# A change to a kernel

A Trainium2 kernel in raw Bass. Each change is traced through the code before it is run; then its result is given, and at the end why.

## The inputs

From the reference program:

~~~python
kernel_name = 'mk_decoder_preln_d1_seqx_r4_de07c7'
~~~

The reference program's inputs, by name, type and shape:

~~~text
x: float32 [8, 512, 256]
ctx_1024: float32 [8, 512, 256]
L0_attn_Wq: float32 [256, 256]
L0_attn_Wk: float32 [256, 256]
L0_attn_Wv: float32 [256, 256]
L0_attn_Wo: float32 [256, 256]
L0_ffn_w_gate: int32 [768, 256]
L0_ffn_w_up: int32 [768, 256]
L0_ffn_w_down: int32 [256, 768]
~~~

## The kernel

This version passes the check below. Parts that the changes do not touch are left out, as marked.

~~~python
import concourse.bass as bass
from concourse import mybir
from contextlib import ExitStack
def decoder_kernel(nc, x, ctx, wq, wk, wv, wo, w_gate, w_up, w_down, ramp, fill, masks, parts_dram, out):
    f32, bf16, f32r, i32 = mybir.dt.float32, mybir.dt.bfloat16, mybir.dt.float32r, mybir.dt.int32
    ALU, ACT, AX = mybir.AluOpType, mybir.ActivationFunctionType, mybir.AxisListType
    B, T, D = x.shape
    HD = 16
    NH = D // HD
    HID = w_gate.shape[1]
    NT = T // 128
    KC = D // 128
    NHID = HID // 128
    NG = 4
    GH = NH // NG
    HH = NH // 2
    ROWS = [(0, 0, 0, 3), (48, 0, 1, 2), (80, 0, 2, 1)]
    R_MAX = HD * 6 + 3
    R_ALL = R_MAX + 3
    S, X = 0, 1
    QS, KS, KX, QX = 0, 1, 2, 3
# ... lines 22 to 24 left out
    LAST = B - 1
# ... lines 26 to 33 left out
    EXPS = [sum(len(chunks(u, kt)) for kt in range(NT)) for u in (S, X)]
# ... lines 35 to 39 left out
    def is_at(t, value):
        return isinstance(t, int) and t == value
# ... lines 42 to 47 left out
    def exp_no(u, t, g, c):
        return NG * EXPS[S] * self_before(u, t) + NG * EXPS[X] * cross_before(u, t) + EXPS[u] * g + c
    def max_no(u, t, g, i):
        return GH * NT * job(u, t, g) + i
    SPLIT_PLACE = {(QS, 0): 0, (KS, 0): 1, (QS, 1): 2, (KS, 1): 3, (KX, 0): 4, (QX, 0): 5, (QX, 1): 6, (KX, 1): 7}
    def part_place(w, part):
        return part if w in (QS, QX) else 2 - part
    def split_no(w, m, t):
        place = SPLIT_PLACE[w, m]
# ... lines 57 to 63 stand in the diff
        (X, 2): [("v0", "v1"), ("mt", "ot"), ("kx0", ""), ("", "")],
        (X, 3): [("qx0", ""), ("mt", "ot"), ("qx1", ""), ("kx1", "")],
        (S, 0): [("", ""), ("mt", "ot"), ("", ""), ("", "")],
        (S, 1): [("", "yt0"), ("mt yt1", "ot"), ("gu0", "gu1"), ("gu2", "gu3")],
        (S, 2): [("gu4", "gu5"), ("mt", "ot"), ("dn0", "dn1"), ("gu6", "gu7")],
        (S, 3): [("gu8", "gu9"), ("mt", "ot"), ("gu10", "gu11"), ("", "dn2 dn3")],
        (FIRST, 0): [("", ""), ("mt", ""), ("", ""), ("", "")],
# ... lines 71 to 80 stand in the diff
    def side_bank(u, g, name):
        if name[:2] in ("mt", "ot"):
            return ALL.index((u, g, name)) % 2
        return [n for _, _, n in ALL].index(name) % 2
    def kind_no(name):
        kind = name.rstrip("0123456789")
        return kind, int(name[len(kind):] or 0)
    def sequence(u, name, t):
        kind, _ = kind_no(name)
# ... lines 90 to 93 left out
        return {"xt": t + 2, "qs": t + 2, "ks": t + 2, "v": t + 2, "at": t + 1, "wo": t + 1, "kx": t + 1, "qx": t + 1,
                "yt": t - 2, "gu": t - 2, "dn": t - 2}.get(kind, t)
    def present(u, t, g, name):
        kind, _ = kind_no(name)
        if not isinstance(t, int):
# ... lines 99 to 121 stand in the diff
        if u == S:
            return (S, 1, 0) if is_at(t, 0) else (X, t - 1, 0)
        return (X, LAST, 0) if is_at(t, LAST - 1) else (S, t + 2, 0)
    def prev_job(u, t, g):
        if g:
            return u, t, g - 1
        if u == S:
            return (S, 0, NG - 1) if is_at(t, 1) else (X, t - 2, NG - 1)
        return (X, LAST - 1, NG - 1) if is_at(t, LAST) else (S, t + 1, NG - 1)
    def max_job(u, t, g):
        if g < 2:
# ... lines 133 to 139 stand in the diff
            return es.enter_context(nc.sbuf_tensor(name, shape, dt))
        def sem(name):
            return es.enter_context(nc.semaphore(name))
        LQ = [sb("lq_self", [128, NH, T], bf16), sb("lq_cross", [128, NH, T], bf16)]
        LK = [sb("lk_self", [128, NH, T], bf16), sb("lk_cross", [128, NH, T], bf16)]
        V = [sb("v_self", [128, NT, NH, 2 * HD]), sb("v_cross", [128, NT, NH, 2 * HD])]
        P = [sb(f"probs{i}", [128, GH, T]) for i in range(2)]
        x_in = sb("x_in", [128, NT, D])
        ctx_in = sb("ctx_in", [128, NT, D])
        x1 = sb("x1", [128, NT, D])
# ... lines 150 to 157 left out
        parts = [sb(f"parts{i}", [128, 3, T], bf16) for i in range(2)]
        rest = [sb(f"rest{i}", [128, T]) for i in range(2)]
# ... lines 160 to 177 left out
        Wq, Wk, Wv = ([sb(f"w{n}_{a}", [128, KC, D], f32r) for a in ("hi", "lo")] for n in "qkv")
        Wg, Wu = ([sb(f"w{n}_{a}", [128, KC, HID], f32r) for a in ("hi", "lo")] for n in "gu")
        Wd = [sb(f"wd_{a}", [128, NHID, D], f32r) for a in ("hi", "lo")]
        wq_in, wk_in, wv_in = att[:, 0:KC, :], att[:, KC:2 * KC, :], x2[:, 0:KC, :]
        wg_in = P[0][:, :, :].rearrange("p h t -> p (h t)").bitcast(i32)[:, 0:KC * HID].rearrange("p (c n) -> p c n", c=KC)
        wu_in = P[1][:, :, :].rearrange("p h t -> p (h t)").bitcast(i32)[:, 0:KC * HID].rearrange("p (c n) -> p c n", c=KC)
        wd_in = [x1[:, :, :].bitcast(i32), x2[:, NT - (NHID - NT):NT, :].bitcast(i32)]
        score_ps = [es.enter_context(nc.psum_tensor(f"score_ps{i}", [128, 512], f32)) for i in range(RING)]
        max_ps = [es.enter_context(nc.psum_tensor(f"max_ps{i}", [128, 512], f32)) for i in range(MAX_RING)]
        pv_ps = es.enter_context(nc.psum_tensor("pv_ps", [128, 512], f32))
        side_ps = [es.enter_context(nc.psum_tensor(f"side{i}", [128, 512], f32)) for i in range(2)]
        s_const, s_w, s_wi, s_x, s_ctx, s_out = (sem(n) for n in ("const_in", "w_in", "wi_in", "x_in", "ctx_in", "out"))
# ... lines 190 to 193 left out
        s_set, s_ident, s_whi, s_w_set = sem("set"), sem("identity"), sem("w_hi"), sem("w_set")
        s_low, s_low_ps = sem("low_parts"), sem("low_ps")
        s_max_ps, s_max = sem("max_ps"), sem("max_taken")
        s_mpart, s_mt_ps, s_mt = sem("max_parts"), sem("mt_ps"), sem("mt_taken")
        s_score, s_exp, s_pv, s_pvout = sem("score_ps"), sem("exp"), sem("pv_ps"), sem("pv_taken")
        s_ot_ps, s_rden, s_ot = sem("ot_ps"), sem("rden"), sem("ot_taken")
        s_sp_ps, s_hi, s_rest, s_mid, s_lo = (sem(n) for n in ("split_ps", "part_hi", "part_rest", "part_mid", "part_lo"))
# ... lines 201 to 204 left out
        s_att_ps, s_att, s_wo_ps, s_x1, s_x2 = (sem(n) for n in ("attT_ps", "attT_taken", "wo_ps", "x1", "x2"))
# ... lines 206 to 211 left out
        def wait_apart(engine, semaphore, value):
            engine.wait_ge(semaphore, value)
            engine.sem_inc(s_carry, 1)
        @block.sync
        def _(sp):
            def load_x(t):
                if not is_at(t, 0):
                    wait_apart(sp, s_ln[0], NT * t)
                sp.dma_start(x_in[:, :, :], x[t, :, :].rearrange("(c p) d -> p c d", p=128)).then_inc(s_x, 16)
            def load_x_again(t):
                if is_at(t, 0):
                    wait_apart(sp, s_w_set, 7)
                else:
                    wait_apart(sp, s_moved, t)
                    wait_apart(sp, s_ln[1], NT * t)
                sp.dma_start(x1[:, :, :], x[t, :, :].rearrange("(c p) d -> p c d", p=128)).then_inc(s_again, 16)
            def load_ctx(t):
                if not is_at(t, 0):
                    wait_apart(sp, s_sp_ps, split_no(KX, 1, t - 1) + 1)
                    wait_apart(sp, s_vx, t)
                sp.dma_start(ctx_in[:, :, :], ctx[t, :, :].rearrange("(c p) d -> p c d", p=128)).then_inc(s_ctx, 16)
            def split(w, m, t):
                n = split_no(w, m, t)
                sp.wait_ge(s_lo, n + 1)
# ... lines 236 to 243 stand in the diff
                    sp.dma_start(to[row:row + HD * n_parts, HH * m:HH * m + HH, :],
                                 parts_dram[w, m, first:first + n_parts, :, :].rearrange("a (d h) c -> (a d) h c", h=HH)
                                 ).then_inc(s_rows[u][m], 16)
            def store(t):
                sp.wait_ge(s_y, NT * (t + 2))
                sp.dma_start(out[t, :, :].rearrange("(c p) d -> p c d", p=128), result(t)[:, :, :]).then_inc(s_out, 16)
            load_x(0)
            for to, w in ((wq_in, wq), (wk_in, wk), (wv_in, wv), (Wo[:, :, :], wo)):
                sp.dma_start(to, w.rearrange("(c p) n -> p c n", p=128)).then_inc(s_w, 16)
            sp.dma_start(maskb[:, :, :], masks[:, 0:2, :]).then_inc(s_const, 16)
            sp.dma_start(identb[:, :], masks[:, 2, :]).then_inc(s_const, 16)
            for u in (S, X):
                sp.dma_start(LQ[u][R_MAX - 3:R_MAX, :, :], fill).then_inc(s_const, 16)
                sp.dma_start(LK[u][R_MAX:R_ALL, :, :], fill).then_inc(s_const, 16)
                sp.dma_start(LK[u][R_MAX - 3:R_MAX, :, :], ramp[u, :, :, :]).then_inc(s_const, 16)
            load_ctx(0)
            sp.dma_start(wg_in, w_gate.rearrange("(c p) n -> p c n", p=128)).then_inc(s_wi, 16)
            sp.dma_start(wu_in, w_up.rearrange("(c p) n -> p c n", p=128)).then_inc(s_wi, 16)
            sp.dma_start(wd_in[0], w_down[0:128 * NT, :].rearrange("(c p) n -> p c n", p=128)).then_inc(s_wi, 16)
            sp.dma_start(wd_in[1], w_down[128 * NT:HID, :].rearrange("(c p) n -> p c n", p=128)).then_inc(s_wi, 16)
# ... lines 264 to 292 left out
            sp.wait_ge(s_out, 16 * (B + 1))
        @block.gpsimd
        def _(pool):
# ... lines 296 to 302 left out
            def norm(i, t):
                wait_apart(pool, s_aggr[i], NT * (t + 1))
                nc.gpsimd.tensor_scalar(var_eps[:, :], mv[:, :, 1], EPS, None, ALU.add).then_inc(s_vare[i], 1)
                pool.wait_ge(s_vare[i], t + 1)
                nc.gpsimd.tensor_tensor(rstd[:, :], var_eps[:, :], mhalf[:, :], ALU.pow).then_inc(s_rstd[i], 1)
            def max_parts(u, t, g):
                j, b = job(u, t, g), g % 2
                left = mxr[b]
                wait_apart(pool, s_max, max_no(u, t, g, GH * NT - 1) + 1)
                nc.gpsimd.tensor_copy(mxp[b][:, :, 0, :], mx[b][:, :, :]).then_inc(s_mpart, 1)
                pool.wait_ge(s_mpart, 5 * j + 1)
                nc.gpsimd.tensor_tensor(left[:, 0, :, :], mx[b][:, :, :], mxp[b][:, :, 0, :], ALU.subtract).then_inc(s_mpart, 1)
                wait_apart(pool, s_mpart, 5 * j + 2)
                nc.gpsimd.tensor_copy(mxp[b][:, :, 1, :], left[:, 0, :, :]).then_inc(s_mpart, 1)
                pool.wait_ge(s_mpart, 5 * j + 3)
                nc.gpsimd.tensor_tensor(left[:, 1, :, :], left[:, 0, :, :], mxp[b][:, :, 1, :], ALU.subtract).then_inc(s_mpart, 1)
                wait_apart(pool, s_mpart, 5 * j + 4)
# ... lines 320 to 327 stand in the diff
                if not is_at(t, 0):
                    pool.wait_ge(s_pv, NT * job(X, t - 1, NG))
                wait_apart(pool, s_ctx, 16 * (t + 1))
                nc.gpsimd.tensor_copy(V[X][:, :, :, 0:HD].rearrange("p c (m h) d -> p (c m) h d", m=2),
                                      ctx_in[:, :, :].rearrange("p c (m d h) -> p (c m) h d", m=2, d=HD)).then_inc(s_vx, 1)
            def move_x1(t):
                wait_apart(pool, s_x1, 2 * (t + 1))
                wait_apart(pool, s_out, 16 * (t + 1))
                nc.gpsimd.tensor_copy(x2[:, :, :], x1[:, :, :]).then_inc(s_moved, 1)
            def hidden_low(t, k):
                pool.wait_ge(s_hhi, 2 * NHID * t + k + 1)
                nc.gpsimd.tensor_tensor(hid[1][:, k % NHID, :], hid32[k % 2], hid[0][:, k % NHID, :].bitcast(f32),
                                        ALU.subtract).then_inc(s_hlo, 1)
            def side_work(name, t):
                kind, m = kind_no(name)
                if kind in ("qs", "ks", "kx", "qx"):
                    split({"qs": QS, "ks": KS, "kx": KX, "qx": QX}[kind], m, t)
                elif kind == "gu":
                    hidden_low(t, m)
            def attention(u, t):
                for g in range(NG):
                    for kt in range(NT):
                        for end in range(2):
                            for name, _ in beside(u, t, g, kt, end, back=1):
                                side_work(name, sequence(u, name, t))
                        if (u, g, kt) == (X, 0, 0) and not (isinstance(t, int) and t >= LAST - 1):
# ... lines 354 to 360 stand in the diff
                        if (u, g, kt) == (S, 2, 0) and not (isinstance(t, int) and t <= 1):
                            v_cross(t - 1)
                        if (u, g, kt) == (S, 0, 2) and is_at(t, 0):
                            v_cross(0)
                        if (u, g, kt) == (S, 1, 1) and is_at(t, 0):
                            norm(0, 1)
                    ahead = max_job(u, t, g)
                    if ahead:
                        max_parts(*ahead)
                for name, _ in beside(u, t, NG - 1, NT - 1, 1):
                    side_work(name, sequence(u, name, t))
# ... lines 372 to 379 stand in the diff
            for n, name in enumerate(AFTER_FIRST):
                side_work(name, sequence(X, name, -1))
                if n == 5:
                    max_parts(S, 1, 0)
                    norm(1, 0)
            max_parts(S, 1, 1)
            attention(S, 1)
            with pool.Fori(0, LAST - 1) as t:
# ... lines 388 to 396 stand in the diff
            attention(X, LAST)
            norm(2, LAST)
            for name in AFTER_FINAL:
                side_work(name, LAST)
        @block.tensor
        def _(pe):
# ... lines 403 to 411 left out
            def transpose4(src, m, at, sem_to, free):
                ps = side_ps[at]
                side_banks[at].take(free)
                for c in range(NT):
                    last = nc.tensor.transpose(ps[:, 128 * c:128 * c + 128], src[:, c, 128 * m:128 * m + 128], ident[:, :])
                last.then_inc(sem_to, 1)
            def passes(to, a, b, where_a, where_b, k, n, terms):
                for i, (x, y) in enumerate(terms):
                    last = nc.tensor.matmul(to, a[x][where_a], b[y][where_b], start=k == i == 0, stop=k == n - 1 and i == len(terms) - 1)
# ... lines 421 to 426 left out
            def project(w_sb, m, t, at, sem_to, free):
                side_banks[at].take(free)
                pe.wait_ge(s_xt, KC * (t + 1))
                for k in range(KC):
                    last = passes(side_ps[at][:, :], w_sb, aT, (slice(None), k, slice(128 * m, 128 * m + 128)),
                                        (slice(None), k, slice(None)), k, KC, ALL_TERMS)
                last.then_inc(sem_to, 1)
            def values(half, t, at):
                side_banks[at].take((s_v, 2 * t + half + 1))
                for c in range(2):
                    r = 2 * half + c
                    for k in range(KC):
                        last = passes(side_ps[at][:, 256 * c:256 * c + 256], aT, Wv,
                                            (slice(None), k, slice(128 * r, 128 * r + 128)), (slice(None), k, slice(None)), k, KC, ALL_TERMS)
                last.then_inc(s_v_ps, 1)
            def out_projection(half, t, at):
                ps = side_ps[at]
                side_banks[at].take((s_x1, 2 * t + half + 1))
                pe.wait_ge(s_att, KC * (t + 1))
                for c in range(2):
                    r = 2 * half + c
                    for k in range(KC):
                        last = nc.tensor.matmul(ps[:, 256 * c:256 * c + 256], oT[:, k, 128 * r:128 * r + 128],
                                                Wo[:, k, :], start=k == 0, stop=k == KC - 1)
                last.then_inc(s_wo_ps, 1)
            def max_transposes(u, t, g, at):
                j = job(u, t, g)
                side_banks[at].take((s_mt, j + 1))
                pe.wait_ge(s_mpart, 5 * j + 5)
                for c in range(NT):
                    last = nc.tensor.transpose(side_ps[at][:, :].bitcast(bf16)[0:3 * GH, 128 * c:128 * c + 128],
                                               mxp[g % 2][:, c, :, :].rearrange("p a h -> p (a h)"), identb[:, :])
                last.then_inc(s_mt_ps, 1)
            def out_transposes(u, t, g, at):
# ... lines 461 to 463 left out
                for c in range(NT):
                    last = nc.tensor.transpose(side_ps[at][:, 128 * c:128 * c + 128], pv_sb[:, 128 * c:128 * c + 128], ident[:, :])
                last.then_inc(s_ot_ps, 1)
            def gate_up(t, k, at, low_parts):
                half, i = k // NHID, k % NHID
                side_banks[at].take((s_hid, 2 * NHID * t + k + 1))
                pe.wait_ge(s_yt, KC * (t + 1))
                for j, w_sb in enumerate((Wg, Wu)):
                    for k in range(KC):
                        last = passes(side_ps[at][:, 256 * j:256 * j + 256], w_sb, aT,
                                            (slice(None), k, slice(128 * i, 128 * i + 128)),
                                            (slice(None), k, slice(256 * half, 256 * half + 256)), k, KC, GATE_UP[low_parts])
                last.then_inc(s_gu_ps, 1)
            def down(t, r, at, low_parts):
                side_banks[at].take((s_y, NT * (t + 1) + r + 1))
                pe.wait_ge(s_hlo, NHID * (2 * t + 2 + r // 2 + 1))
                for k in range(NHID):
                    last = passes(side_ps[at][:, 0:256], hid, Wd, (slice(None), k, slice(128 * (r % 2), 128 * (r % 2) + 128)),
                                        (slice(None), k, slice(None)), k, NHID, DOWN[low_parts])
                last.then_inc(s_dn_ps, 1)
            def side_work(u, t, g, name, tt, low_parts=True):
                (kind, m), at = kind_no(name), side_bank(u, g, name)
                if kind == "mt":
                    max_transposes(*next_job(u, t, g), at)
                elif kind == "ot":
                    out_transposes(*prev_job(u, t, g), at)
                elif kind == "xt":
                    pe.wait_ge(s_ln[0], NT * (tt + 1))
                    transpose4(ln, m, at, s_xt_ps, (s_xt, KC * tt + m + 1))
                elif kind == "yt":
                    pe.wait_ge(s_ln[2], NT * (tt + 1))
                    transpose4(ln, m, at, s_yt_ps, (s_yt, KC * tt + m + 1))
                elif kind in ("qs", "ks"):
                    w = QS if kind == "qs" else KS
                    project(Wq if w == QS else Wk, m, tt, at, s_sp_ps, (s_rest, split_no(w, m, tt) + 1))
                elif kind == "kx":
                    pe.wait_ge(s_ctx, 16 * (tt + 1))
                    transpose4(ctx_in, m, at, s_sp_ps, (s_rest, split_no(KX, m, tt) + 1))
                elif kind == "qx":
                    pe.wait_ge(s_ln[1], NT * (tt + 1))
                    transpose4(ln, m, at, s_sp_ps, (s_rest, split_no(QX, m, tt) + 1))
                elif kind == "at":
                    pe.wait_ge(s_ot, job(S, tt, NG - 1) + 1)
                    transpose4(att, m, at, s_att_ps, (s_att, KC * tt + m + 1))
                elif kind == "wo":
                    out_projection(m, tt, at)
                elif kind == "v":
                    values(m, tt, at)
                elif kind == "gu":
                    gate_up(tt, m, at, low_parts)
                else:
                    down(tt, m, at, low_parts)
            def max_product(u, t, g, i):
                n, b = max_no(u, t, g, i), max_bank(g, i)
                h, r = GH * g + i // NT, i % NT
                if i == 0 and g % 2 == 0:
                    pe.wait_ge(s_rows[u][g // 2], 16 * 6 * (t + 1))
                max_banks[b].take((s_max, n + 1))
                keys = 128 * (r + 1) if u == S else T
                last = nc.tensor.matmul(max_ps[b][:, 0:keys], LQ[u][0:R_MAX, h, 128 * r:128 * r + 128],
                                        LK[u][0:R_MAX, h, 0:keys], start=True, stop=u == X)
                if u == S:
                    last = nc.tensor.matmul(max_ps[b][:, keys - 128:keys], identb[:, :], maskb[:, 0, :],
                                            start=False, stop=True)
                last.then_inc(s_max_ps, 1)
            def scores(u, t, g, kt, c, heads):
                b, wd = score_bank(u, g, c), width(u, kt)
                score_banks[b].take((s_exp, exp_no(u, t, g, c) + 1))
                for i, hh in enumerate(heads):
                    h = GH * g + hh
                    last = nc.tensor.matmul(score_ps[b][:, wd * i:wd * i + wd], LK[u][0:R_ALL, h, 128 * kt:128 * kt + 128],
                                            LQ[u][0:R_ALL, h, T - wd:T], start=True, stop=u == X)
                    if u == S:
                        last = nc.tensor.matmul(score_ps[b][:, wd * i:wd * i + 128], identb[:, :], maskb[:, 1, :],
                                                start=False, stop=True)
                last.then_inc(s_score, 1)
            def weigh(u, t, g, kt):
                if kt == 0:
                    pv_bank.take((s_pvout, job(u, t, g) + 1))
                pe.wait_ge(s_exp, exp_no(u, t, g, sum(len(chunks(u, k)) for k in range(kt + 1)) - 1) + 1)
                wd = width(u, kt)
                for hh in range(GH):
                    last = nc.tensor.matmul(pv_ps[32 * hh:32 * hh + 32, T - wd:T], V[u][:, kt, GH * g + hh, :],
                                            P[kt % 2][:, hh, 0:wd], start=kt == 0, stop=kt == NT - 1)
                last.then_inc(s_pv, 1)
            def attention(u, t, trailing, low_parts=True):
                for g in range(NG):
                    pe.wait_ge(s_mrow[g % 2], 48 * (NG // 2 * (self_before(u, t) + cross_before(u, t)) + g // 2 + 1))
# ... lines 552 to 575 left out
            def loop_entry(t):
# ... lines 577 to 581 left out
                for c in range(EXPS[S] - RING, EXPS[S]):
                    score_banks[score_bank(S, NG - 1, c)].free = (s_exp, exp_no(S, t + 1, NG - 1, c) + 1)
            pe.wait_ge(s_ident, 2)
            pe.wait_ge(s_const, 16 * 8)
# ... lines 586 to 593 stand in the diff
                    max_product(S, 0, g, i)
                if g == 0:
                    max_transposes(S, 0, 0, 0)
            trailing = attention(S, 0, None)
            weigh(*trailing)
            out_transposes(S, 0, NG - 1, 0)
# ... lines 600 to 609 left out
            pe.wait_ge(s_ot, job(S, 1, NG - 2) + 1)
            pe.wait_ge(s_mt, job(X, 0, 0) + 1)
            pe.wait_ge(s_w_set, 7)
# ... lines 613 to 622 left out
            with pe.Fori(0, LAST - 1) as t:
                loop_entry(t)
                trailing = attention(X, t, (S, t + 1, NG - 1, NT - 1))
                both_ways(lambda low_parts: attention(S, t + 2, trailing, low_parts))
            loop_entry(LAST - 1)
# ... lines 628 to 644 stand in the diff
                for name in AFTER_FINAL:
                    side_work(S, LAST + 2, 0, name, LAST, low_parts)
            both_ways(final)
        @block.scalar
        def _(act):
            def max_rows(u, t, g, at):
                act.wait_ge(s_mt_ps, job(u, t, g) + 1)
                nc.scalar.copy(mT[g % 2][:, :], side_ps[at][:, :].bitcast(bf16)[0:3 * GH, 0:T]).then_inc(s_mt, 1)
            def max_rows_load(u, t, g):
                act.wait_ge(s_mt, job(u, t, g) + 1)
                for a in range(3):
                    act.dma_start(LQ[u][R_MAX + a:R_MAX + a + 1, GH * g:GH * g + GH, :],
                                  mT[g % 2][GH * a:GH * a + GH, :]).then_inc(s_mrow[g % 2], 16)
# ... lines 658 to 661 left out
            def high(w, m, t, at):
# ... lines 663 to 666 left out
                nc.scalar.activation(parts[b][:, part_place(w, 0), :], side_ps[at][:, :], ACT.Copy,
                                     scale=SCALE if w in (QS, QX) else 1.0).then_inc(s_hi, 1)
            def gate_tanh(t, k, at):
                act.wait_ge(s_gu_ps, 2 * NHID * t + k + 1)
                nc.scalar.activation(gate[k % 2], side_ps[at][:, 0:T // 2], ACT.Tanh, scale=W_SCALE / 2).then_inc(s_tanh, 1)
            def hidden_high(t, k):
                if k == NHID:
                    act.wait_ge(s_dn_ps, NT * t + 2)
                act.wait_ge(s_hid, 2 * NHID * t + k + 1)
                nc.scalar.copy(hid[0][:, k % NHID, :], hid32[k % 2]).then_inc(s_hhi, 1)
            def side_work(u, t, g, name, tt):
                (kind, m), at = kind_no(name), side_bank(u, g, name)
                if kind == "mt":
                    max_rows(*next_job(u, t, g), at)
                elif kind == "xt":
                    act.wait_ge(s_xt_ps, KC * tt + m + 1)
                    nc.scalar.copy(aT[0][:, m, :], side_ps[at][:, :]).then_inc(s_xhi, 1)
                elif kind == "yt":
                    act.wait_ge(s_yt_ps, KC * tt + m + 1)
                    nc.scalar.copy(aT[0][:, m, :], side_ps[at][:, :]).then_inc(s_yhi, 1)
                elif kind in ("qs", "ks", "kx", "qx"):
                    high({"qs": QS, "ks": KS, "kx": KX, "qx": QX}[kind], m, tt, at)
                elif kind == "at":
                    if m == 0 and not is_at(tt, 0):
                        act.wait_ge(s_hlo, 2 * NHID * tt)
                    act.wait_ge(s_att_ps, KC * tt + m + 1)
                    nc.scalar.copy(oT[:, m, :], side_ps[at][:, :]).then_inc(s_att, 1)
                elif kind == "v":
                    act.wait_ge(s_v_ps, 2 * tt + m + 1)
                    nc.scalar.copy(V[S][:, 2 * m:2 * m + 2, :, 0:HD],
                                   side_ps[at][:, :].rearrange("p (c h d) -> p c h d", c=2, d=HD)).then_inc(s_v, 1)
                elif kind == "gu":
                    gate_tanh(tt, m, at)
            def side_work_after(u, t, g, name, tt):
                kind, m = kind_no(name)
                if kind == "mt":
                    max_rows_load(*next_job(u, t, g))
                elif kind == "gu":
                    hidden_high(tt, m)
            def attention(u, t, trailing):
                for g in range(NG):
                    for kt in range(NT):
# ... lines 709 to 712 left out
                        for end, cs in enumerate(halves(u, kt)):
                            for c, heads in cs:
                                act.wait_ge(s_score, exp_no(u, t, g, c) + 1)
# ... lines 716 to 727 left out
            def first_rows(u, t, g, at):
                max_rows(u, t, g, at)
                max_rows_load(u, t, g)
# ... lines 731 to 733 left out
            act.wait_ge(s_w_set, 5)
            trailing = attention(S, 0, None)
            pv_out(*trailing)
            for n, name in enumerate(AFTER_FIRST):
                side_work(X, -1, 0, name, sequence(X, name, -1))
                if n == 7:
                    first_rows(S, 1, 0, 0)
            attention(S, 1, None)
            with act.Fori(0, LAST - 1) as t:
                trailing = attention(X, t, (S, t + 1, NG - 1))
# ... lines 744 to 758 stand in the diff
                side_work(S, LAST + 2, 0, name, LAST)
                if n:
                    side_work_after(S, LAST + 2, 0, AFTER_FINAL[n - 1], LAST)
        @block.vector
        def _(dve):
            def norm(i, src, t, tiles=range(NT)):
                for c in tiles:
                    nc.vector.bn_stats(stats[:, c, :], src[:, c, :]).then_inc(s_stat[i], 1)
                if tiles[-1] == NT - 1:
                    for c in range(NT):
                        wait_apart(dve, s_stat[i], NT * t + c + 1)
                        nc.vector.bn_aggr(mv[:, c, :], stats[:, c, :]).then_inc(s_aggr[i], 1)
            def norm_end(i, src, t, tiles=range(NT)):
                if tiles[0] == 0:
                    dve.wait_ge(s_rstd[i], t + 1)
                for c in tiles:
                    rows, to = src[:, c, :], ln[:, c, :]
                    if i == 1:
                        rows, to = rows.rearrange("p (m h d) -> p m d h", m=2, d=HD), to.rearrange("p (m d h) -> p m d h", m=2, d=HD)
                    nc.vector.tensor_scalar(to, rows, mv[:, c, 0:1], rstd[:, c:c + 1], ALU.subtract, ALU.mult).then_inc(s_ln[i], 1)
            def take_max(u, t, g, i):
                keys = 128 * (i % NT + 1) if u == S else T
                dve.wait_ge(s_max_ps, max_no(u, t, g, i) + 1)
                nc.vector.tensor_reduce(mx[g % 2][:, i % NT, i // NT:i // NT + 1], max_ps[max_bank(g, i)][:, 0:keys], AX.X,
                                        ALU.max, negate=True).then_inc(s_max, 1)
            def low(m, t, at, sem_hi, sem_lo):
                dve.wait_ge(sem_hi, KC * t + m + 1)
                nc.vector.tensor_tensor(aT[1][:, m, :], side_ps[at][:, :], aT[0][:, m, :].bitcast(f32), ALU.subtract).then_inc(sem_lo, 1)
            def left_over(w, m, t, at):
                n, b = split_no(w, m, t), SPLIT_PLACE[w, m] % 2
# ... lines 789 to 794 stand in the diff
                src = side_ps[at][:, :].rearrange("p (c h e) -> p c h e", c=NT, h=GH)
                nc.vector.reciprocal(rden[g % 2][:, :, :], src[:, :, :, HD]).then_inc(s_rden, 1)
                dve.wait_ge(s_rden, j + 1)
                to = att[:, :, HD * GH * g:HD * GH * (g + 1)].rearrange("p c (h d) -> p c h d", d=HD)
                nc.vector.tensor_tensor(to, src[:, :, :, 0:HD], rden[g % 2][:, :, :].unsqueeze(3).broadcast_to([128, NT, GH, HD]),
                                        ALU.mult).then_inc(s_ot, 1)
            def add_wo(t, half, at):
# ... lines 802 to 804 left out
                nc.vector.tensor_tensor(rows, side_ps[at][:, :].rearrange("p (c d) -> p c d", c=2), rows, ALU.add).then_inc(s_x1, 1)
            def add_att(t):
                dve.wait_ge(s_ot, job(X, t, NG - 1) + 1)
# ... lines 808 to 810 left out
            def hidden(t, k, at):
                n = 2 * NHID * t + k
                dve.wait_ge(s_hlo, 2 * NHID + n - 1)
# ... lines 814 to 823 left out
            def side_work(u, t, g, name, tt):
                (kind, m), at = kind_no(name), side_bank(u, g, name)
                if kind == "ot":
                    head_outputs(*prev_job(u, t, g), at)
                elif kind in ("qs", "ks", "kx", "qx"):
                    left_over({"qs": QS, "ks": KS, "kx": KX, "qx": QX}[kind], m, tt, at)
                elif kind == "xt":
                    low(m, tt, at, s_xhi, s_xt)
                elif kind == "yt":
                    low(m, tt, at, s_yhi, s_yt)
                elif kind == "wo":
                    add_wo(tt, m, at)
                elif kind == "gu":
# ... lines 837 to 842 stand in the diff
                    if place == (X, 0, 0, 0):
                        dve.wait_ge(s_x, 16 * (t + 3))
                        norm(0, x_in, t + 2, low_rows)
                    elif place == (X, 0, 0, 1):
                        norm(0, x_in, t + 2, high_rows)
                    elif place == (X, 0, 1, 1):
                        dve.wait_ge(s_hlo, 2 * NHID * (t + 1))
# ... lines 850 to 856 stand in the diff
                    elif place == (X, 1, 3, 1):
                        norm(1, x1, t + 1, high_rows)
                    elif place == (X, 2, 0, 1):
                        norm_end(1, x1, t + 1, low_rows)
                    elif place == (X, 2, 1, 0):
                        norm_end(1, x1, t + 1, high_rows)
                if u == S and not (isinstance(t, int) and t <= 1):
# ... lines 864 to 872 left out
                    elif place == (S, 1, 0, 0):
                        norm_end(2, result(t - 2), t - 2, high_rows)
                if u == S and is_at(t, 0):
                    if place == (S, 1, 0, 1):
                        dve.wait_ge(s_x, 16 * 2)
# ... lines 878 to 884 stand in the diff
                        dve.wait_ge(s_low, 3)
                        nc.vector.tensor_reduce(low_max[:, 3:4], low_max[:, 0:3], AX.X, ALU.max).then_inc(s_low, 1)
            def cross_out(t):
                add_att(t)
# ... lines 889 to 904 left out
            def split_weights(n, w_in, w_sb, k0, k1):
                nc.vector.tensor_copy(w_sb[0][:, k0:k1, :], w_in).then_inc(s_whi, 1)
                dve.wait_ge(s_whi, n + 1)
                nc.vector.tensor_tensor(w_sb[1][:, k0:k1, :], w_in, w_sb[0][:, k0:k1, :].bitcast(f32),
                                        ALU.subtract).then_inc(s_w_set, 1)
            dve.sem_inc(s_y, NT)
# ... lines 911 to 927 stand in the diff
            attention(S, 0)
            head_outputs(S, 0, NG - 1, 0)
            dve.wait_ge(s_low_ps, 1)
            nc.vector.tensor_reduce(low_any[:, :], side_ps[1][0:1, 0:128], AX.X, ALU.max).then_inc(s_low, 1)
            dve.wait_ge(s_low, 5)
            nc.vector.tensor_scalar(low_flag[:, :], low_any[:, :], 0.0, None, ALU.not_equal).then_inc(s_low, 1)
            for n, name in enumerate(AFTER_FIRST):
# ... lines 935 to 939 left out
                if name == "wo1":
                    dve.wait_ge(s_x1, 2)
                    norm(1, x1, 0)
            attention(S, 1)
            with dve.Fori(0, LAST - 1) as t:
                attention(X, t)
                attention(S, t + 2)
# ... lines 947 to 960 stand in the diff
            cross_out(LAST)
            dve.wait_ge(s_hlo, 2 * NHID * B)
            norm_end(2, x1, LAST)
            for name in AFTER_FINAL:
                side_work(S, LAST + 2, 0, name, LAST)
def kernel(**inputs):
# ... lines 967 to 972 left out
    B, T, D = a["x"].shape
    NH = 16
    def three_parts(v):
        parts = []
# ... lines 977 to 999 left out
    parts = nc.dram_tensor("parts_dram", (4, 2, 3, 128, T), mybir.dt.bfloat16, kind="Internal").ap()
# ... lines 1001 to 1004 left out
~~~

## The check

Each version is built for the chip and then run in the instruction-level simulator with its race detector on. The run must end, and the outputs must be finite and agree with the reference within bounds. A version can fail by a data race, a semaphore race, a deadlock, NaN or inf, wrong values, a read of memory that it has not written, or a refusal by the build. The simulator fills memory that was never written with NaN and refuses most reads of bytes that still belong to an earlier tile.

## Change 1, to the kernel above

~~~diff
--- before.py
+++ after.py
@@ -57,7 +57,7 @@
         if w in (QS, KS):
             return place if is_at(t, 0) else 8 * t - 4 + place
         return 8 * t + place if is_at(t, LAST) else 8 * t + 4 + place
-    FIRST, FINAL = "first", "final"
+    FIRST, NEXT, FINAL = "first", "next to last", "final"
     BESIDE = {
         (X, 0): [("", ""), ("mt", "ot"), ("", "xt0"), ("xt1", "qs0")],
         (X, 1): [("ks0", "at0"), ("mt at1", "ot"), ("wo0", "wo1"), ("qs1", "ks1")],
@@ -71,10 +71,14 @@
         (FIRST, 1): [("", ""), ("mt", "ot"), ("", ""), ("", "")],
         (FIRST, 2): [("xt0", "xt1"), ("mt", "ot"), ("qs0", ""), ("ks0", "")],
         (FIRST, 3): [("", ""), ("", "ot"), ("", ""), ("", "")],
-        (FINAL, 0): [("gu4", "gu5"), ("mt", ""), ("", "dn0"), ("dn1", "gu6")],
-        (FINAL, 1): [("gu7", ""), ("mt", "ot"), ("gu8", ""), ("gu9", "")],
-        (FINAL, 2): [("gu10", ""), ("mt", "ot"), ("gu11", ""), ("", "")],
-        (FINAL, 3): [("dn2", "dn3"), ("", "ot"), ("", ""), ("", "")],
+        (FINAL, 0): [("gu2", "gu3"), ("mt", "gu4"), ("gu5", ""), ("dn0", "dn1")],
+        (FINAL, 1): [("gu6", "gu7"), ("mt", "ot"), ("gu8", "gu9"), ("gu10", "")],
+        (FINAL, 2): [("gu11", ""), ("mt", "ot"), ("", "dn2"), ("dn3", "")],
+        (FINAL, 3): [("", ""), ("", "ot"), ("", ""), ("", "")],
+        (NEXT, 0): [("", ""), ("mt", "ot"), ("at0", "at1"), ("wo0", "wo1")],
+        (NEXT, 1): [("kx0", ""), ("mt", "ot"), ("", ""), ("qx0", "")],
+        (NEXT, 2): [("qx1", ""), ("mt", "ot"), ("kx1", ""), ("", "")],
+        (NEXT, 3): [("", ""), ("", "ot"), ("", ""), ("", "")],
     }
     PLACES = [(u, g, kt, end) for u in (X, S) for g in range(NG) for kt in range(NT) for end in range(2)]
     ALL = [(u, g, name) for u, g, kt, end in PLACES for name in BESIDE[u, g][kt][end].split()]
@@ -99,23 +103,21 @@
             return True
         if u == S and t == 1:
             return kind == "mt" or kind == "ot" and g > 0
-        if u == X and t == LAST - 1:
-            return kind not in ("xt", "qs", "ks", "v") and not (kind == "mt" and g == NG - 1)
         return True
     def beside(u, t, g, kt, end, back=0):
         n = PLACES.index((u, g, kt, end)) - back
         if n < 0 or PLACES[n][0] != u:
             return []
         _, g, kt, end = PLACES[n]
-        table = FIRST if u == S and is_at(t, 0) else FINAL if u == X and is_at(t, LAST) else u
+        table = FIRST if u == S and is_at(t, 0) else FINAL if u == X and is_at(t, LAST) else NEXT if u == X and is_at(t, LAST - 1) else u
         return [(name, g) for name in BESIDE[table, g][kt][end].split() if present(u, t, g, name)]
-    BEFORE_FIRST = ["xt0", "xt1", "qs0", "ks0", "qs1", "ks1", "v0", "v1"]
+    BEFORE_FIRST = ["xt0", "xt1", "qs0", "ks0", "v0", "v1", "qs1", "ks1"]
     AFTER_FIRST = ["at0", "at1", "qs1", "ks1", "wo0", "wo1", "v0", "v1", "kx0", "qx0", "qx1", "kx1"]
-    BEFORE_FINAL = ["gu0", "gu1", "gu2", "gu3"]
+    BEFORE_FINAL = ["yt0", "yt1", "gu0", "gu1"]
     AFTER_FINAL = ["yt0", "yt1"] + [f"gu{i}" for i in range(NHID + 1)] + ["dn0", "dn1"] + [
         f"gu{i}" for i in range(NHID + 1, 2 * NHID)] + ["dn2", "dn3"]
     PER_ITEM = 3
-    PER_GU = GH * NT // len(BEFORE_FINAL)
+    FINAL_MAXIMA = [8, 8, 12, 16, 16]
     def next_job(u, t, g):
         if g < NG - 1:
             return u, t, g + 1
@@ -133,7 +135,9 @@
             return u, t, g + 2
         if u == S:
             return None if is_at(t, 0) else (X, t - 1, g - 2)
-        return None if isinstance(t, int) and t >= LAST - 1 else (S, t + 2, g - 2)
+        if is_at(t, LAST - 1):
+            return (X, LAST, 0) if g == NG - 1 else None
+        return None if is_at(t, LAST) else (S, t + 2, g - 2)
     es = ExitStack()
     with es:
         def sb(name, shape, dt=f32):
@@ -236,8 +240,8 @@
                 sp.dma_start(parts_dram[w, m, :, :, :].rearrange("a p c -> p a c"),
                              parts[SPLIT_PLACE[w, m] % 2][:, :, :]).then_inc(s_parts_out, 16)
                 wait_apart(sp, s_parts_out, 16 * n + 16)
-                if w in (QX, KX) and m == 1 and not is_at(t, 0):
-                    wait_apart(sp, s_score, exp_no(X, t - 1, NG - 1, EXPS[X] - 1) + 1)
+                if w in (QX, KX) and not is_at(t, 0):
+                    wait_apart(sp, s_score, exp_no(X, t - 1, 2 * m + 1, EXPS[X] - 1) + 1)
                 u = S if w in (QS, KS) else X
                 for row, of_query, of_key, n_parts in ROWS:
                     to, first = (LQ[u], of_query) if w in (QS, QX) else (LK[u], of_key)
@@ -320,8 +324,9 @@
                 nc.gpsimd.tensor_copy(mxp[b][:, :, 2, :], left[:, 1, :, :]).then_inc(s_mpart, 1)
             def split(w, m, t):
                 n, b = split_no(w, m, t), SPLIT_PLACE[w, m] % 2
-                wait_apart(pool, s_rest, n + 1)
-                nc.gpsimd.tensor_copy(parts[b][:, part_place(w, 1), :], rest[b][:, :]).then_inc(s_mid, 1)
+                if not isinstance(t, int):
+                    wait_apart(pool, s_rest, n + 1)
+                    nc.gpsimd.tensor_copy(parts[b][:, part_place(w, 1), :], rest[b][:, :]).then_inc(s_mid, 1)
                 pool.wait_ge(s_mid, n + 1)
                 nc.gpsimd.tensor_tensor(parts[b][:, part_place(w, 2), :], rest[b][:, :], parts[b][:, part_place(w, 1), :], ALU.subtract).then_inc(s_lo, 1)
             def v_cross(t):
@@ -354,7 +359,7 @@
                             norm(0, t + 2)
                         if (u, g, kt) == (X, 0, 0) and not is_at(t, LAST):
                             move_x1(t)
-                        if (u, g, kt) == (X, 1, 3) and not is_at(t, LAST):
+                        if (u, g, kt) == ((X, 1, 0) if is_at(t, LAST - 1) else (X, 1, 3)) and not is_at(t, LAST):
                             norm(1, t + 1)
                         if (u, g, kt) == (S, 0, 3) and not (isinstance(t, int) and t <= 1):
                             norm(2, t - 2)
@@ -372,8 +377,8 @@
             pool.sem_inc(s_hlo, 2 * NHID)
             pool.wait_ge(s_set, 1)
             norm(0, 0)
-            for w, m in ((QS, 0), (KS, 0), (QS, 1), (KS, 1)):
-                split(w, m, 0)
+            for name in BEFORE_FIRST:
+                side_work(name, 0)
             max_parts(S, 0, 0)
             max_parts(S, 0, 1)
             attention(S, 0)
@@ -388,9 +393,8 @@
                 attention(X, t)
                 attention(S, t + 2)
             attention(X, LAST - 1)
+            norm(2, LAST - 1)
             v_cross(LAST)
-            norm(2, LAST - 1)
-            max_parts(X, LAST, 0)
             for name in BEFORE_FINAL:
                 side_work(name, LAST - 1)
             max_parts(X, LAST, 1)
@@ -586,8 +590,8 @@
             pe.wait_ge(s_w, 16 * 4)
             pe.wait_ge(s_set, 3)
             for name in BEFORE_FIRST:
-                if name == "qs0":
-                    pe.wait_ge(s_w_set, 3)
+                if name in ("qs0", "v0"):
+                    pe.wait_ge(s_w_set, 2 if name == "qs0" else 3)
                 side_work(X, -2, 0, name, 0)
             for g in range(2):
                 for i in range(GH * NT):
@@ -628,17 +632,14 @@
             trailing = attention(X, LAST - 1, (S, LAST, NG - 1, NT - 1))
             weigh(*trailing)
             out_transposes(X, LAST - 1, NG - 1, 0)
-            for i in range(GH * NT):
-                max_product(X, LAST, 0, i)
-            for name in ("yt0", "yt1"):
-                side_work(S, LAST + 1, 0, name, LAST - 1)
+            max_transposes(X, LAST, 0, 1)
             def final(low_parts):
+                for i in range(FINAL_MAXIMA[0]):
+                    max_product(X, LAST, 1, i)
                 for n, name in enumerate(BEFORE_FINAL):
                     side_work(S, LAST + 1, 0, name, LAST - 1, low_parts)
-                    for i in range(PER_GU * n, PER_GU * (n + 1)):
+                    for i in range(FINAL_MAXIMA[n], FINAL_MAXIMA[n + 1]):
                         max_product(X, LAST, 1, i)
-                    if n == 1:
-                        max_transposes(X, LAST, 0, 0)
                 trailing = attention(X, LAST, None, low_parts)
                 weigh(*trailing)
                 out_transposes(X, LAST, NG - 1, 0)
@@ -744,15 +745,11 @@
                 attention(S, t + 2, trailing)
             trailing = attention(X, LAST - 1, (S, LAST, NG - 1))
             pv_out(*trailing)
-            for name in ("yt0", "yt1"):
+            first_rows(X, LAST, 0, 1)
+            for name in BEFORE_FINAL:
                 side_work(S, LAST + 1, 0, name, LAST - 1)
-            for n, name in enumerate(BEFORE_FINAL):
-                side_work(S, LAST + 1, 0, name, LAST - 1)
-                if n:
-                    side_work_after(S, LAST + 1, 0, BEFORE_FINAL[n - 1], LAST - 1)
-                if n == 1:
-                    first_rows(X, LAST, 0, 0)
-            side_work_after(S, LAST + 1, 0, BEFORE_FINAL[-1], LAST - 1)
+            for name in BEFORE_FINAL:
+                side_work_after(S, LAST + 1, 0, name, LAST - 1)
             trailing = attention(X, LAST, None)
             pv_out(*trailing)
             for n, name in enumerate(AFTER_FINAL):
@@ -789,6 +786,9 @@
                 dve.wait_ge(s_hi, n + 1)
                 nc.vector.scalar_tensor_tensor(rest[b][:, :], side_ps[at][:, :], SCALE if w in (QS, QX) else 1.0,
                                                parts[b][:, part_place(w, 0), :], ALU.mult, ALU.subtract).then_inc(s_rest, 1)
+                if isinstance(t, int):
+                    dve.wait_ge(s_rest, n + 1)
+                    nc.vector.tensor_copy(parts[b][:, part_place(w, 1), :], rest[b][:, :]).then_inc(s_mid, 1)
             def head_outputs(u, t, g, at):
                 j = job(u, t, g)
                 dve.wait_ge(s_ot_ps, j + 1)
@@ -837,6 +837,7 @@
                     hidden(tt, m, at)
                 elif kind == "dn":
                     output(tt, m, at)
+            FFN_WEIGHTS_AT = [(S, 2, 1, 1), (S, 2, 3, 1)]
             def norm_step(u, t, g, kt, end):
                 place, low_rows, high_rows = (u, g, kt, end), range(NT // 2), range(NT // 2, NT)
                 if u == X and not (isinstance(t, int) and t >= LAST - 1):
@@ -850,7 +851,17 @@
                         norm_end(0, x_in, t + 2, low_rows)
                     elif place == (X, 0, 2, 0):
                         norm_end(0, x_in, t + 2, high_rows)
-                if u == X and not is_at(t, LAST):
+                if u == X and is_at(t, LAST - 1):
+                    if place == (X, 1, 0, 0):
+                        dve.wait_ge(s_x1, 2 * (t + 2))
+                        norm(1, x1, t + 1, low_rows)
+                    elif place == (X, 1, 0, 1):
+                        norm(1, x1, t + 1, high_rows)
+                    elif place == (X, 1, 1, 1):
+                        norm_end(1, x1, t + 1, low_rows)
+                    elif place == (X, 1, 2, 0):
+                        norm_end(1, x1, t + 1, high_rows)
+                elif u == X and not is_at(t, LAST):
                     if place == (X, 1, 3, 0):
                         dve.wait_ge(s_x1, 2 * (t + 2))
                         norm(1, x1, t + 1, low_rows)
@@ -878,7 +889,11 @@
                         norm(0, x_in, 1)
                     elif place == (S, 1, 2, 1):
                         norm_end(0, x_in, 1)
+                    elif place in FFN_WEIGHTS_AT:
+                        n = FFN_WEIGHTS_AT.index(place)
+                        split_weights(5 + n, *((wd_in[0], Wd, 0, NT), (wd_in[1], Wd, NT, NHID))[n])
                     elif place == (S, 3, 0, 1):
+                        dve.wait_ge(s_w_set, 7)
                         for i, w_sb in enumerate((Wg, Wu, Wd)):
                             nc.vector.tensor_reduce(low_max[:, i:i + 1], w_sb[1][:, :, :].bitcast(f32), AX.XY, ALU.max,
                                                     apply_absolute_value=True).then_inc(s_low, 1)
@@ -911,17 +926,17 @@
             dve.sem_inc(s_out, 16)
             dve.wait_ge(s_x, 16)
             norm(0, x_in, 0)
+            dve.wait_ge(s_w, 16 * 4)
+            split_weights(0, wq_in, Wq, 0, KC)
             norm_end(0, x_in, 0)
-            dve.wait_ge(s_w, 16 * 4)
-            for n, (w_in, w_sb) in enumerate(((wq_in, Wq), (wk_in, Wk), (wv_in, Wv))):
-                split_weights(n, w_in, w_sb, 0, KC)
+            split_weights(1, wk_in, Wk, 0, KC)
             for name in BEFORE_FIRST:
+                if name == "v0":
+                    split_weights(2, wv_in, Wv, 0, KC)
                 side_work(X, -2, 0, name, 0)
-            for n, (w_in, w_sb, k0, k1) in enumerate(((wg_in, Wg, 0, KC), (wu_in, Wu, 0, KC), (wd_in[0], Wd, 0, NT),
-                                                      (wd_in[1], Wd, NT, NHID)), 3):
-                if n == 1:
-                    dve.wait_ge(s_wi, 16 * 4)
-                split_weights(n, w_in, w_sb, k0, k1)
+            dve.wait_ge(s_wi, 16 * 4)
+            split_weights(3, wg_in, Wg, 0, KC)
+            split_weights(4, wu_in, Wu, 0, KC)
             for g in range(2):
                 for i in range(GH * NT):
                     take_max(S, 0, g, i)
@@ -947,14 +962,12 @@
             attention(X, LAST - 1)
             head_outputs(X, LAST - 1, NG - 1, 0)
             cross_out(LAST - 1)
-            for i in range(GH * NT):
-                take_max(X, LAST, 0, i)
+            for i in range(FINAL_MAXIMA[0]):
+                take_max(X, LAST, 1, i)
             norm_end(2, x2, LAST - 1)
-            for name in ("yt0", "yt1"):
-                side_work(S, LAST + 1, 0, name, LAST - 1)
             for n, name in enumerate(BEFORE_FINAL):
                 side_work(S, LAST + 1, 0, name, LAST - 1)
-                for i in range(PER_GU * n, PER_GU * (n + 1)):
+                for i in range(FINAL_MAXIMA[n], FINAL_MAXIMA[n + 1]):
                     take_max(X, LAST, 1, i)
             attention(X, LAST)
             head_outputs(X, LAST, NG - 1, 0)
~~~

### Trace

1. Hunks in order.
- Tables: NEXT added for X at LAST-1, FINAL rewritten. BEFORE_FIRST and BEFORE_FINAL are reordered, and FINAL_MAXIMA replaces PER_GU.
- `max_job`: (X, LAST, 0) becomes the job ahead at g=3 of X LAST-1.
- SP: the s_score wait now covers m=0 too.
- Pool: for integer t the middle part moves to DVE (`parts`, `rest`, s_mid). norm(1, LAST) moves earlier, and so does max_parts(X, LAST, 0).
- PE: s_w_set waits of 2 and 3; `max_transposes(X, LAST, 0, 1)`; 8 maxima inside `final`.
- ACT: first_rows uses bank 1, then four items, then their after-work.
- DVE: the mid copy; Wd splits inside attention(S, 0); earlier norm(1); weight splits interleaved; maxima mirrored.

2. Geometry. gu0..gu11 gives NHID=6; KC=2 (xt0, xt1), NT=4, HH=8, GH=4. wv_in is x2[:, 0:2] and wd_in[1] is x2[:, 2:4], so they are disjoint. wd_in[0] is x1.

3. BEFORE_FIRST. The split order is qs0, ks0, qs1, ks1, matching SPLIT_PLACE 0, 1, 2, 3. PE waits s_w_set 2 at qs0, covering Wq and Wk, and 3 at v0 for Wv. DVE issues split 0, norm_end, split 1, xt0, xt1, qs0, ks0, split 2, qs1, ks1. Could PE block DVE? left_over(ks0) needs only Wk, and split 2 needs nothing from PE. Pool's side_work ignores xt and v. `project` waits s_xt before `values` reads aT. No cycle.

4. Wd splits. DVE runs n=5 at (S,2,1,1) and n=6 at (S,2,3,1); s_whi reaches 6 and 7 in turn. s_wi at 64 was awaited earlier on DVE. The low_max reduction is at (S,3,0,1) behind `dve.wait_ge(s_w_set, 7)`. PE waits s_w_set 7 before the loop. ACT needs only 5, for wg_in and wu_in in P.
Who overwrites x1 or x2 first? `load_x_again(0)` has `wait_apart(sp, s_w_set, 7)`. move_x1(0) waits s_x1 2, raised by add_wo after attention(S, 0). Protected.

5. Can that SP wait now stop something that DVE needs before (S,2,3,1)? DVE waits s_x 32 at (S,1,0,1), from load_x(1). If load_x_again(0) stood ahead of load_x(1) on SP, there would be a cycle. The SP issue list is in the left-out lines, so this cannot be decided from print. The FIRST qs0 and ks0 splits give no such cycle: split 6 on DVE needs neither of their row DMAs.

6. Mid part on DVE. For n: ACT high raises s_hi, DVE writes rest, s_rest n+1, own wait, tensor_copy to parts, s_mid n+1, then pool reads both. The DVE self-wait covers the read-after-write the Trainium skill says a DRAIN does not. Pool's single wait on s_mid also implies rest is complete. DVE's write comes after s_hi; the buffer-reuse wait inside `high` is left out, but `rest` is written at that same point in the old code too, and the mid slot's DMA read is the same DMA as that of the high slot ACT rewrites.

7. s_mid has two incrementing engines. Can a pool wait be met by the wrong one? From preamble to loop: pool has waited on DVE's last s_mid before its own next copy. From loop to X LAST-1: pool's last loop split is kx1 of (X,3), followed by hidden_low of the gu items in S. DVE's `hidden` waits s_hlo on those, well before kx0 at (NEXT,1). So pool's last s_mid precedes DVE's. `sequence` gives an integer on both engines outside the loop and a symbolic value inside it, so neither part is done twice.

8. SP row waits. m=0 writes heads 0..7, read by g 0 and 1; `2 * m + 1` gives g=1, and m=1 gives 3. Max products of those heads come earlier on PE. kx0 at (NEXT,1,0,0) makes SP wait for the scores of g=1, but its parts_out DMA precedes that wait. kx1 needs qx0's parts_out, which follows g=1's scores. (X, LAST, 0) maxima at g=3 need s_rows[X][0], fed by kx0 and qx0, while the qx1/kx1 wait on g=3 scores sits behind them. No cycle. Numbering: LAST-1's last split is 8·LAST+3 and KX0 of LAST is 8·LAST+4, contiguous.

9. NEXT order. `ot` at (0,1,1) handles (S, LAST, 3), then at0 and at1 at (0,2), wo0 and wo1 at (0,3). att is read before the next `ot` at (1,1,1) overwrites g=0 columns. move_x1(LAST-1) sits at (X,0,0), so s_moved reaches LAST for load_x_again(LAST). norm(1) at (1,0,0) follows wo1 by one place as before; norm_end is at (1,1,1) and (1,2,0), with pool's norm after kt=0. qx0 at (1,3,0) waits s_ln[1]. Closed by that wait.

10. Max path. pool's max_parts(X, LAST, 0) after g=3 writes mxp[0]; its last reader, the transposes of (X, LAST-1, 2), ran at g=1 before the PE products whose s_max is awaited. mT[0]: PE waited s_mrow[0] at g=2 before the later transposes, so ACT's copy follows the DMA that read it. PE and ACT both use bank 1. DVE takes (X, LAST, 0) in attention, whose issuing lines are left out but were driven by max_job for other jobs.

11. FINAL_MAXIMA. Initial 0..7; n=0 none, n=1 8..11, n=2 12..15, n=3 none. PE and DVE agree, 16 in total = GH·NT. Both branches of `final` contain them, and the transposes stand outside once.

12. gu items. gu0 and gu1 use gate slots 0 and 1, so ACT may do both tanh items before both hidden_high items. DVE's wait for k=1 is `2 * NHID + n - 1`, satisfied by earlier sequences. gu2 on DVE needs gu0's s_hlo, which ACT and pool give before attention. dn0 at (FINAL,0,3,0) needs gu5 from (0,2,0), whose after-work is at (0,2,1), on scores PE issued earlier. gu6 follows dn1, meeting the s_dn_ps wait; gu11 at (2,0,0) precedes dn2 at (2,2,1). All twelve gu and four dn items appear once.

13. Pool's order at the end: max_parts(X, LAST, 0), norm(2, LAST-1), v_cross(LAST), gu0, gu1, max_parts(X, LAST, 1). norm(2) needs DVE's cross_out, which needs only the LAST-1 output; DVE's 8 maxima need max_ps from PE. PE's max_transposes needs s_mpart, already issued before norm(2), and bank 1 free, by an s_ot that DVE raises inside attention(X, LAST-1). No cycle.

14. Weighing. Every printed dependence closes. The riskiest new access is Wd's late split from x1 and x2, closed by the s_w_set 7 wait in load_x_again(0); the residual risk is that wait's place on SP, a possible deadlock. The two-engine s_mid closes through s_hlo. The forecast is a pass.

Verdict before the run: it passes the check (chance of passing: 77 in 100).

### Result

The version passed the check.

## Why change 1 passed

A near version failed with a data race:

~~~text
RaceCondition: Single-core race (core 0)
READ(wd_lo) without proper synchronization with prior op WRITE(wd_lo) which is DVE instruction #122, but this READ is only synchronized with DVE instructions through #121.
Prior Instruction I-9339 : DVE TensorTensor wait:S[w_hi]>=7 out=[dt.float32r@wd_lo_set+1024:[[1536, 128], [1, 512]]] in=[dt.int32@x2_set+512:[[1024, 128], [1, 512]], dt.float32@wd_hi_set+1024:[[1536, 128], [1, 512]]] op=AluOpType.subtract  update:S[w_set]++1
[cut]
~~~

From that version to this one:

~~~diff
--- before.py
+++ after.py
@@ -894,4 +894,5 @@
                         split_weights(5 + n, *((wd_in[0], Wd, 0, NT), (wd_in[1], Wd, NT, NHID))[n])
                     elif place == (S, 3, 0, 1):
+                        dve.wait_ge(s_w_set, 7)
                         for i, w_sb in enumerate((Wg, Wu, Wd)):
                             nc.vector.tensor_reduce(low_max[:, i:i + 1], w_sb[1][:, :, :].bitcast(f32), AX.XY, ALU.max,
~~~

The edit moves the two `Wd` splits from before `attention(S, 0)` into it, at the two places of `FFN_WEIGHTS_AT`. The second, `split_weights(6, ...)`, now runs at (S, 2, 3, 1), and two places later, (S, 3, 0, 1) reads all of `w_sb[1]` in the `low_max` reductions. Inside `split_weights` the wait on `s_whi` 7 covers only the `tensor_copy`. The subtract that writes `wd_lo` is covered by nothing until a later DVE wait.

The line `dve.wait_ge(s_w_set, 7)` supplies that wait, because each subtract ends in `.then_inc(s_w_set, 1)`. The near version differs by that line alone. Its message names the pair's writer: a `TensorTensor` with wait `w_hi` >= 7, output `wd_lo`, update `w_set`, instruction #122, while the READ is synchronized only through #121. The reader's own line is cut from the message; the read that the added line guards is the `tensor_reduce` over `Wd`.

Deciding rule: the Trainium skill says the DRAIN does not make a same-engine read-after-write safe; the message shows the checker enforces it. In the kernel before the change, the splits preceded `attention(S, 0)`, and later DVE self-waits, such as those on `s_stat` in `norm(0, x_in, 1)`, likely covered them.

On a chip. No chip run of this version is shown, and a pass in the simulator leaves that open.

The trace in hindsight. The forecast was right. Step 4 decided it: it placed the `low_max` reduction behind `dve.wait_ge(s_w_set, 7)`, the line whose removal gives the race. Step 14 ranked the `load_x_again(0)` wait as the key one and did not say that the writer and reader had come close together on DVE.

One phrase of step 1 is false: `BEFORE_FINAL` is not just reordered, since it gains `yt0` and `yt1` and loses `gu2` and `gu3`, which move to the `FINAL` table.

Step 5 rested on the left-out SP order; the pass settles that doubt, since no deadlock arose. Step 10 rested on left-out lines of DVE's `attention`, and step 6 partly on left-out waits in `high`; the pass settles both for the checker. The two-engine `s_mid` of step 7 also met no semaphore race.

To carry over. When a Vector write is moved later to just before a Vector read of the same buffer, check for a wait that covers the writer, such as one on its own completion semaphore, or for an explicit drain; a wait met by the instruction before the writer does not cover it.
